# A change to a kernel

A Trainium2 kernel in raw Bass. Each change is traced through the code before it is run; then its result is given, and at the end why.

## The inputs

From the reference program:

~~~python
kernel_name = 'mk_gnn_resnorm_d2_gnn_r8_81a827'
~~~

The reference program's inputs, by name, type and shape:

~~~text
x: float32 [6250, 128]
src: int32 [100000]
dst: int32 [100000]
edge_attr_128: float32 [100000, 128]
edge_type_100: int32 [100000]
L0_gnn_fc_w: float32 [512, 128]
L0_gnn_attn: float32 [100, 4, 128]
L1_gnn_W: float32 [128, 128]
L1_gnn_b: float32 [128]
L1_gnn_a1_w: float32 [128]
L1_gnn_a1_b: float32 [1]
L1_gnn_a2_w: float32 [128]
L1_gnn_a2_b: float32 [1]
~~~

## The kernel

This version passes the check below. Parts that the changes do not touch are left out, as marked.

~~~python
from contextlib import ExitStack
import concourse.bass as bass
from concourse import mybir
ALU = mybir.AluOpType
ACT = mybir.ActivationFunctionType
AX = mybir.AxisListType
F32 = mybir.dt.float32
BF16 = mybir.dt.bfloat16
I32 = mybir.dt.int32
U16 = mybir.dt.uint16
F16 = mybir.dt.float16
P = 128
N = 6250
E = 100000
NP = P * -(-N // P)
BN = 122
BMUL, BSHIFT = 2149, 18
NS = -(-N // BN)
NX = NS * BN
NLAST = N - (NS - 1) * BN
PMAIN = 112
CHUNKS = [(q, min(q + 8, NS)) for q in range(0, NS, 8)]
EARLY = 32
RUNS = [(0, EARLY)] + [c for c in CHUNKS if c[0] >= EARLY]
BY_DVE = [q for q in range(NS) if (q % 4 == 3 if q < EARLY else q % 2 == 1)]
BY_ACT = [q for q in range(NS) if q not in BY_DVE]
HC = 4
HCHUNKS = NS // HC
TG = 4
GE = TG * P
G0 = 4 * -(-E // (4 * GE))
EP = G0 * GE
T0 = G0 * TG
HALF = T0 // 2
G1 = 8 * -(-(G0 + NS) // 8)
G1_LEAST = 8 * -(-G0 // 8)
T1 = G1 * TG
W = 64
NREL, NH = 100, 4
D4 = NH * P
SLOTS = 4
S1 = 8
LAG = 5
AHEAD = 5
D1 = 4
HROW = P + 2
HX = P + 3
OROW = P + 1
BIG = 1.0e30
SLOPE0, SLOPE1, EPS = 0.2, 0.01, 1e-5
J = 32
PARTS3 = 3
RSLOTS = 4
RLAG = 3
CH = -(-T1 // P)
TS = CH * P * P
TRASH = 2 * TS
MAX_PASSES = max(-(-NP // W), GE // J)
PASS_IN = 16 * TG * G0 // SLOTS
PASS_SC = 16 * G0 // SLOTS
PAIR_BITS = 10
def build(nc, x, x_t, e, src_pg, dst_pg, dst_g, rel_g, fcT, attn, WT, Wn, b, a1, a1b, a2, a2b, out):
    with ExitStack() as ctx:
        def sb(name, shape, dt=F32):
            return ctx.enter_context(nc.sbuf_tensor(name, shape, dt))
        def sem(name):
            return ctx.enter_context(nc.semaphore(name))
        def sems(name, n):
            return [sem(f"{name}{i}") for i in range(n)]
        base_dram = nc.dram_tensor("base_dram", (2, G0), I32).ap()
        table = nc.dram_tensor("sorted_edges", (TRASH + NS * J, 1), F32).ap()
        h_dram = nc.dram_tensor("h_rows", (NX, HROW), F32).ap()
        loc_dram = nc.dram_tensor("sorted_sources", (TS // GE, GE), BF16).ap()
# ... lines 74 to 103 left out
        pk = sb("pk", [P, G0, TG], I32)
# ... lines 105 to 107 left out
        left = sb("left", [NS, G0])
        spot_m = sb("spot_m", [NS, G0])
        spot_i = sb("spot_i", [NS, G0], I32)
        blk_odd = sb("blk_odd", [NS, 1], I32)
        side = sb("side", [NS, 1])
        trash = sb("trash", [NS, 1])
# ... lines 114 to 145 left out
        xg = room[:, 0:rows_end].rearrange("p (s u k) -> p s u k", s=SLOTS, u=TG)
        e_sb = room[:, rows_end:e_end].rearrange("p (s u k) -> p s u k", s=SLOTS, u=TG)
        msg = room[:, e_end:].rearrange("p (s u k) -> p s u k", s=2, u=TG)
        rel_sb = sb("rel_sb", [NREL, 2, GE], I32)
        rel_abs = sb("rel_abs", [NREL, GE])
        rel_oh = sb("rel_oh", [NREL, 2, GE], BF16)
        pks = sb("pks", [P, SLOTS, TG], I32)
        boh = sb("boh", [P, 2, TG, NS])
        joh = sb("joh", [P, 2, TG, J])
        runs = sb("runs", [NS, SLOTS, J])
        ridx = sb("ridx", [NS, SLOTS], I32)
        w_sb = sb("w_sb", [P, 2, 2, D4])
        z = sb("z", [P, 2, 2, D4])
        y = sb("y", [P, 2, 2, D4])
        hs = sb("hs", [P, TG, D4 // 2])
        doh = sb("doh", [P, 2, TG, W])
        idx1 = sb("idx1", [P, S1, TG], I32)
# ... lines 163 to 186 left out
        hg = [hg_all[:, k, :, :] for k in range(S1)]
# ... lines 188 to 200 left out
        sd = y_flat[:, 0:CH * P].bitcast(I32)
        ssf = y_high[:, 0:CH * P]
        s1_rest = accT[:, 0:G1]
        both = z_flat[:, 0:CH * P].bitcast(I32)
# ... lines 205 to 209 left out
        before = accT[0:NS, 2 * GE:2 * GE + T0]
# ... lines 211 to 221 left out
        FP = [ctx.enter_context(nc.psum_tensor(f"FP{i}", [P, 2, 512], F32)) for i in range(2)]
        WP = [ctx.enter_context(nc.psum_tensor(f"WP{i}", [P, 512], F32)) for i in range(2)]
        def turned(q):
            return FP[q // HC % 2][0:BN, 0, q % HC * P:(q % HC + 1) * P]
        def h_raw(q):
            bank = (FP[q // HC % 2][0:BN, 1, :], WP[q // HC % 2][0:BN, :])[q % HC // 2]
            return bank[:, q % 2 * HX:(q % 2 + 1) * HX]
        EPS_T = ctx.enter_context(nc.psum_tensor("EP", [P, 512], F32))
        AP_ = ctx.enter_context(nc.psum_tensor("AP", [P, 512], F32))
        def rows_of(k):
            return FP[k % 2][:, 0, :]
        def back_of(k):
            return (EPS_T[:, 0:2 * TG * PARTS3], FP[0][:, 1, 0:2 * TG * PARTS3])[k % 2]
        def sums_of(k):
            return (AP_[:, 0:OROW], FP[1][:, 1, 0:OROW])[k % 2]
# ... lines 237 to 271 left out
        e_in = sems("e_in", SLOTS)
        rel_in = sems("rel_in", 2)
        xg_in = sems("xg_in", SLOTS)
        sc_in = sems("sc_in", SLOTS)
# ... lines 276 to 282 left out
        r_copied = sem("r_copied")
        t_sum = sem("t_sum")
        t_turned = sem("t_turned")
        pool_turn = sem("pool_turn")
        sp_turn = sem("sp_turn")
        dve_turn = sem("dve_turn")
        pk_ready = sem("pk_ready")
        rel_absd = sem("rel_absd")
        rel_ready = sem("rel_ready")
        f_done = sem("f_done")
        w_done = sem("w_done")
        w_copied = sem("w_copied")
        z_done = sem("z_done")
        y_done = sem("y_done")
        hs_done = sem("hs_done")
        msg_ready = sem("msg_ready")
        doh_ready = sem("doh_ready")
        agg_done = sem("agg_done")
        acc_done = sem("acc_done")
        s_passes = sem("s_passes")
        s_count = sem("s_count")
        pass_sems = (*e_in, *rel_in, pk_ready, rel_absd, rel_ready, f_done, w_done,
                     w_copied, z_done, y_done, hs_done, msg_ready, doh_ready, agg_done, acc_done,
                     boh_ready, joh_ready, x_added, r_done, r_copied)
        pass_end = sem("pass_end")
        meet_turn = sem("meet_turn")
        pass_go = sem("pass_go")
        win_step = sem("win_step")
# ... lines 311 to 321 left out
        n_x1 = sem("n_x1")
# ... lines 323 to 338 left out
        g_in = sems("g_in", S1)
        i1_ready = sem("i1_ready")
# ... lines 341 to 344 left out
        s_dec = sem("s_dec")
# ... lines 346 to 355 left out
        step_done = sem("step_done")
# ... lines 357 to 360 left out
        NLOADS = 12
        def pass_count(eng):
            eng.wait_ge(s_passes, 1)
            return eng.value_load(passes[0:1, 0:1], min_val=1, max_val=MAX_PASSES)
        def group_count(eng):
            eng.wait_ge(s_count, 1)
            return eng.value_load(more_groups[0:1, 0:1], min_val=0, max_val=G1 - G1_LEAST)
        def meet(eng, p):
            eng.sem_inc(pass_end, 1)
            eng.wait_ge(pass_go, p + 1)
            eng.sem_inc(meet_turn, 1)
        block = ctx.enter_context(nc.Block())
        @block.sync
        def _(sp):
# ... lines 375 to 399 left out
            def group(g, k, lead):
                if not lead:
                    sp.wait_ge(f_done, 2 * (g - SLOTS + 1))
                sp.dma_start(e_sb[:, k % SLOTS, :, :],
                             e[bass.ds(g * P, P), :].rearrange("p (u k) -> p u k", u=TG)).then_inc(e_in[k % SLOTS], 16)
                if k >= 2 or not lead:
                    sp.wait_ge(rel_absd, g - 1)
                sp.dma_start(rel_sb[:, k % 2, :],
                             rel_g[bass.ds(g, 1), :].to_broadcast([NREL, GE])).then_inc(rel_in[k % 2], 16)
            with sp.Fori(0, pass_count(sp)) as p:
                for k in range(SLOTS):
# ... lines 411 to 413 left out
                for k in range(SLOTS):
                    sp.wait_ge(sc_in[k], PASS_SC * (p + 1))
                    sp.sem_inc(sp_turn, 1)
                sp.wait_ge(pass_end, 4)
# ... lines 418 to 424 left out
            def sources(g, k, lead):
                if not lead:
                    sp.wait_ge(mT_ready, g - RSLOTS + 1)
                sp.dma_start(loc_row[:, k % RSLOTS, :],
                             loc_dram[bass.ds(g, 1), :].to_broadcast([P, GE])).then_inc(loc_in[k % RSLOTS], 16)
            for c in range(HCHUNKS):
                sp.wait_ge(n_hb, HC * (c + 1))
# ... lines 432 to 456 left out
        @block.gpsimd
        def _(pool):
            pool.iota(iota_i[:, :], pattern=[[1, 2 * P]], base=0, channel_multiplier=0).then_inc(s_iota, 1)
            pool.iota(iota_ci[:, :], pattern=[[0, 1]], base=0, channel_multiplier=1).then_inc(s_iota, 1)
            pool.wait_ge(s_filled, 16)
            def group(g, k, lead):
                pool.wait_ge(pk_ready, g + 1)
                if not lead:
                    pool.wait_ge(x_added, g - SLOTS + 1)
                pool.sem_inc(pool_turn, 1)
                for u in range(TG):
                    pool.indirect_dma_start(xg[:, k, u, 0:P], None, x[:, :], bass.IndirectOffsetOnAxis(
                        ap=pks[:, k, u:u + 1], axis=0)).then_inc(xg_in[k], 16)
            def scatter(g, k, lead):
                pool.wait_ge(r_copied, 2 * g + 2)
                if k:
                    pool.wait_ge(sc_in[k - 1], PASS_SC * p + 16 + (g - k) * 4)
                elif not lead:
                    pool.wait_ge(sc_in[SLOTS - 1], PASS_SC * p + g * 4)
                pool.sem_inc(pool_turn, 1)
                pool.indirect_dma_start(table[:, :], bass.IndirectOffsetOnAxis(ap=ridx[:, k:k + 1], axis=0),
                                        runs[:, k, :], None).then_inc(sc_in[k], 16)
            with pool.Fori(0, pass_count(pool)) as p:
                for k in range(SLOTS):
                    group(k, k, True)
                    if k >= RLAG:
                        scatter(k - RLAG, k - RLAG, True)
# ... lines 484 to 488 left out
                for k in range(SLOTS):
                    pool.wait_ge(xg_in[k], PASS_IN * (p + 1))
                meet(pool, p)
            pool.memset(o_all, 0.0).then_inc(o_zero, 1)
            for c in range(HCHUNKS):
                pool.wait_ge(n_hb, HC * (c + 1))
                pool.dma_start(h_dram.rearrange("(b p) k -> p b k", p=BN)[PMAIN:BN, HC * c:HC * (c + 1), :],
                               h_sb[PMAIN:BN, HC * c:HC * (c + 1), 0:HROW]).then_inc(h_small, 16)
            pool.wait_ge(h_out, 16 * HCHUNKS)
            pool.wait_ge(h_small, 16 * HCHUNKS)
            def group1(g, k, lead):
                pool.wait_ge(i1_ready, g + 1)
                if not lead:
                    pool.wait_ge(step_done, g - S1 + 5)
                pool.sem_inc(pool_turn, 1)
                for u in range(TG):
                    pool.indirect_dma_start(hg[k][:, u, :], None, h_dram[:, :], bass.IndirectOffsetOnAxis(
                        ap=idx1[:, k, u:u + 1], axis=0)).then_inc(g_in[k], 16)
            more = group_count(pool)
            for k in range(S1):
                group1(k, k, True)
            for g in range(S1, G1_LEAST - S1):
                group1(g, g % S1, False)
            with pool.Fori(G1_LEAST - S1, pool.snap(more + (G1_LEAST - S1 + 1)), S1) as i:
                for k in range(S1):
                    group1(i + k, k, False)
            for q0, q1 in CHUNKS:
                full = min(q1, NS - 1)
                pool.wait_ge(fin_act, sum(q < q1 for q in BY_ACT))
                pool.wait_ge(fin_dve, sum(q < q1 for q in BY_DVE))
                pool.dma_start(out[q0 * BN:full * BN, :].rearrange("(b p) k -> p b k", p=BN)[PMAIN:BN, :, :],
                               xn[PMAIN:BN, q0:full, :]).then_inc(out_small, 16)
            pool.wait_ge(out_small, 16 * len(CHUNKS))
        @block.scalar
        def _(act):
# ... lines 524 to 529 left out
                nc.scalar.activation(pair_gap, pair_b, ACT.Abs, bias=neg_row[:, m:m + 1]).then_inc(s_gap, 1)
                act.wait_ge(s_gap, m // 2 + 1)
                if m >= 5:
                    act.wait_ge(s_picked, m - 3)
                nc.scalar.activation(in_pair[2 + m // 2 % 2], pair_gap, ACT.Relu, bias=1.0,
                                     scale=-1.0).then_inc(s_member_act, 1)
            def numbers(g, k, lead):
                if not lead:
                    act.wait_ge(xg_in[k], PASS_IN * p + 16 * TG + (g - k - SLOTS) * 16)
                nc.scalar.activation(pks[:, k, :], pk[:, bass.ds(g, 1), :].rearrange("p o k -> p (o k)"),
                                     ACT.Copy).then_inc(pk_ready, 1)
            def relation(g, k, lead):
                act.wait_ge(rel_in[k % 2], 16 + (g - k % 2) * 8)
                if not (lead and k == 0):
                    act.wait_ge(rel_ready, g)
                nc.scalar.activation(rel_abs[:, :], rel_sb[:, k % 2, :], ACT.Abs,
                                     bias=neg_col[0:NREL, :]).then_inc(rel_absd, 1)
                act.wait_ge(rel_absd, g + 1)
                if k >= 2 or not lead:
                    act.wait_ge(w_done, TG * (g - 1))
                nc.scalar.activation(rel_oh[:, k % 2, :], rel_abs[:, :], ACT.Relu, bias=1.0,
                                     scale=-1.0).then_inc(rel_ready, 1)
            def copy(g, k, lead, u):
                act.wait_ge(w_done, TG * g + u + 1)
                if u % 2 == 0 and not (lead and 2 * k + u // 2 < 2):
                    act.wait_ge(z_done, 2 * g + u // 2 - 1)
                nc.scalar.activation(w_sb[:, u // 2, u % 2, :], WP[u % 2][:, :], ACT.Copy).then_inc(w_copied, 1)
            def blocks(g, k, lead):
                if k >= 2 or not lead:
                    act.wait_ge(r_done, g - 1)
                for u in range(TG):
                    ins = nc.scalar.activation(boh[:, k % 2, u, :],
                                               onehot[:, :, bass.ds(g * TG + u, 1)].rearrange("p b o -> p (b o)"),
                                               ACT.Identity, bias=0.0, scale=pay[:, bass.ds(g * TG + u, 1)])
                ins.then_inc(boh_ready, 1)
            def compact(g, k, lead):
                act.wait_ge(r_done, g + 1)
                if not lead:
                    act.wait_ge(sc_in[k], PASS_SC * p + 16 + (g - k - SLOTS) * 4)
                nc.scalar.activation(runs[:, k, :], EPS_T[0:NS, 0:J], ACT.Copy).then_inc(r_copied, 1)
                nc.scalar.activation(ridx[:, k:k + 1], spot_i[:, bass.ds(g, 1)], ACT.Copy).then_inc(r_copied, 1)
            def step(g, k, lead, left=SLOTS):
                blocks(g, k, lead)
                copy(g, k, lead, 0)
                copy(g, k, lead, 1)
                if left > 1:
                    relation(g + 1, (k + 1) % SLOTS, lead and k < SLOTS - 1)
                copy(g, k, lead, 2)
                if left > 2:
                    numbers(g + 2, (k + 2) % SLOTS, lead and k < SLOTS - 2)
                copy(g, k, lead, 3)
                compact(g, k, lead)
            with act.Fori(0, pass_count(act)) as p:
                numbers(0, 0, True)
                numbers(1, 1, True)
                relation(0, 0, True)
                for k in range(SLOTS):
                    step(k, k, True)
                for g in range(SLOTS, G0 - SLOTS):
                    step(g, g % SLOTS, False)
                for k in range(SLOTS):
                    step(G0 - SLOTS + k, k, False, SLOTS - k)
                act.wait_ge(pk_ready, G0)
                act.wait_ge(rel_ready, G0)
                act.wait_ge(w_copied, TG * G0)
                act.wait_ge(r_copied, 2 * G0)
                meet(act, p)
            for c in range(HCHUNKS + 1):
                if c:
                    act.wait_ge(m_rs, c)
                    for q in range(HC * (c - 1), HC * c):
                        nc.scalar.activation(xn[:, q, :], turned(q), ACT.Identity, bias=nmr[:, q:q + 1],
                                             scale=rstd[:, q:q + 1]).then_inc(n_x1, 1)
                if c < HCHUNKS:
                    run = slice(HC * c, HC * (c + 1))
                    act.wait_ge(m_var, c + 1)
                    nc.scalar.activation(rstd[:, run], mv[:, run, 1], ACT.Sqrt, bias=eps_col[0:BN, :]).then_inc(m_std, 1)
                if c == HCHUNKS // 2:
                    act.wait_ge(t_turned, 1)
                    nc.scalar.activation(both[:, 0:4 * P], EPS_T[:, :], ACT.Copy)
                    nc.scalar.activation(both[:, 4 * P:CH * P], AP_[:, 0:(CH - 4) * P], ACT.Copy).then_inc(t_cast, 1)
            act.wait_ge(s_dec, 1)
            def idx(g, k, lead):
                if not lead:
                    act.wait_ge(g_in[k], 16 * TG + (g - k - S1) * 8)
                nc.scalar.activation(idx1[:, k, :], sd[:, bass.ds(g * TG, TG)], ACT.Copy).then_inc(i1_ready, 1)
            def block_s1(g, k, lead):
                if not lead:
                    act.wait_ge(step_done, g - S1 + 2)
                nc.scalar.activation(mparts[:, k, 0, :], s1_parts[:, bass.ds(g, 1), :].rearrange("p o c -> p (o c)"),
                                     ACT.Copy).then_inc(s1_ready, 1)
            def penalty(g, k, lead):
                act.wait_ge(mT_ready, g + 1)
                if k >= SLOTS or not lead:
                    act.wait_ge(v_done, g - 3)
                nc.scalar.activation(pen[:, k % SLOTS, :], mT[:, k % SLOTS, :], ACT.Identity, bias=neg_big[:, :],
                                     scale=BIG).then_inc(pen_ready, 1)
            def decays(g, k, lead):
                act.wait_ge(m_ready, g + 1)
                if k >= SLOTS or not lead:
                    act.wait_ge(st_ready, g - 3)
                nc.scalar.activation(decay[:, k % SLOTS:k % SLOTS + 1], dm[:, k % SLOTS:k % SLOTS + 1], ACT.Exp).then_inc(decay_ready, 1)
            def probs(g, k, lead):
                act.wait_ge(ed_ready, g + 1)
                if k >= 2 or not lead:
                    act.wait_ge(h_scaled, TG * (g - 1))
                nc.scalar.activation(pr[:, k % 2, :], ed[:, k % 2, :], ACT.Exp).then_inc(pr_ready, 1)
            def scale(g, k, lead):
                act.wait_ge(pr_ready, g + 1)
                for u in range(TG):
                    nc.scalar.activation(hg[k][:, u, 0:P + 1], hg[k][:, u, 0:P + 1], ACT.Identity, bias=0.0,
                                         scale=pr[:, k % 2, u:u + 1]).then_inc(h_scaled, 1)
            def step1(g, k, lead, ahead=True):
                if ahead:
                    penalty(g + 2, (k + 2) % S1, lead and k < S1 - 2)
                if not (lead and k < 2):
                    probs(g - 2, (k - 2) % S1, lead)
                    scale(g - 2, (k - 2) % S1, lead)
                if not (lead and k == 0):
                    decays(g - 1, (k - 1) % S1, lead)
            more = group_count(act)
            tail = act.snap(more + (G1_LEAST - S1))
            for k in range(AHEAD):
                idx(k, k, True)
            act.wait_ge(l1_ready, 1)
            for k in range(AHEAD):
                block_s1(k, k, True)
            penalty(0, 0, True)
            penalty(1, 1, True)
            for k in range(S1):
                idx(k + AHEAD, (k + AHEAD) % S1, k < S1 - AHEAD)
                block_s1(k + AHEAD, (k + AHEAD) % S1, k < S1 - AHEAD)
                step1(k, k, True)
            for g in range(S1, G1_LEAST - 2 * S1):
                idx(g + AHEAD, (g + AHEAD) % S1, False)
                block_s1(g + AHEAD, (g + AHEAD) % S1, False)
                step1(g, g % S1, False)
            with act.Fori(G1_LEAST - 2 * S1, act.snap(more + (G1_LEAST - 2 * S1 + 1)), S1) as i:
                for k in range(S1):
                    idx(i + k + AHEAD, (k + AHEAD) % S1, False)
                    block_s1(i + k + AHEAD, (k + AHEAD) % S1, False)
                    step1(i + k, k, False)
            for k in range(S1):
                if k < S1 - AHEAD:
                    idx(tail + (k + AHEAD), k + AHEAD, False)
                    block_s1(tail + (k + AHEAD), k + AHEAD, False)
                step1(tail + k, k, False, k < S1 - 2)
            for k in range(S1 - 2, S1):
                probs(tail + k, k, False)
                scale(tail + k, k, False)
            decays(tail + (S1 - 1), S1 - 1, False)
# ... lines 681 to 689 left out
        def _(pe):
# ... lines 691 to 721 left out
            def products(g, k, lead, u):
                pair = 2 * g + u // 2
                if u == 0:
                    pe.wait_ge(e_in[k], 16 + (g - k) * 4)
                if u % 2 == 0 and not (lead and 2 * k + u // 2 < 2):
                    pe.wait_ge(z_done, pair - 1)
                mm = pe.matmul(FP[u // 2][:, u % 2, :], e_sb[:, k, u, :], fc_sb[:, :],
                               start=True, stop=True)
                if u % 2 == 1:
                    mm.then_inc(f_done, 1)
                if u == 0:
                    pe.wait_ge(rel_ready, g + 1)
                if not (lead and TG * k + u < 2):
                    pe.wait_ge(w_copied, TG * g + u - 1)
                for j in range(3):
                    mm = pe.matmul(WP[u % 2][:, :], rel_oh[:, k % 2, u * P:(u + 1) * P], at_p[:, j, :],
                                   start=(j == 0), stop=(j == 2))
                mm.then_inc(w_done, 1)
            def aggregate(g, k, lead):
                pe.wait_ge(x_added, g + 1)
                pe.wait_ge(doh_ready, g + 1)
                if not (lead and k == 0):
                    pe.wait_ge(acc_done, g)
                for u in range(TG):
                    mm = pe.matmul(AP_[:, 0:W], msg[:, k % 2, u, :], doh[:, k % 2, u, :], start=(u == 0),
                                   stop=(u == TG - 1))
                mm.then_inc(agg_done, 1)
            def compact(g, k, lead):
                pe.wait_ge(joh_ready, g + 1)
                pe.wait_ge(boh_ready, g + 1)
                if not (lead and k == 0):
                    pe.wait_ge(r_copied, 2 * g)
                for u in range(TG):
                    mm = pe.matmul(EPS_T[0:NS, 0:J], boh[:, k % 2, u, :], joh[:, k % 2, u, :],
                                   start=(u == 0), stop=(u == TG - 1))
                mm.then_inc(r_done, 1)
            def group(g, k, lead):
                products(g, k, lead, 0)
                products(g, k, lead, 1)
                if not (lead and k < 2):
                    aggregate(g - 2, (k - 2) % SLOTS, lead)
                products(g, k, lead, 2)
                products(g, k, lead, 3)
                compact(g, k, lead)
# ... lines 766 to 775 left out
            for c in range(HCHUNKS):
                blocks = range(HC * c, HC * (c + 1))
                if c >= 2:
                    pe.wait_ge(n_x1, HC * (c - 1))
                for q in blocks:
                    mm = pe.transpose(turned(q), accT[:, q * BN:(q + 1) * BN], ident[:, :])
# ... lines 782 to 793 left out
            pe.wait_ge(n_hb, NS)
            pe.wait_ge(t_cast, 1)
            pe.transpose(EPS_T[0:NS, 0:BN], h_sb[:, :, HX - 1], ident[0:BN, 0:BN]).then_inc(n_s1t, 1)
            pe.wait_ge(n_s1c, 1)
            pe.matmul(AP_[:, 0:G1], s1t[:, :], bg[:, :], start=True, stop=True).then_inc(n_s1g, 1)
            pe.wait_ge(l1_ready, 1)
            def rows(g, k, lead):
                pe.wait_ge(g_in[k], 16 * TG + (g - k) * 8)
                if k >= 2 or not lead:
                    pe.wait_ge(v_done, g - 1)
                for u in range(TG):
                    mm = pe.matmul(rows_of(k)[:, u * P:(u + 1) * P], hg[k][:, u, P + 1:P + 2].to_broadcast([P, P]),
                                   ident[:, :], start=True, stop=True)
                return mm
            def back(g, k, lead):
                pe.wait_ge(m_ready, g + 1)
                pe.wait_ge(s1_ready, g + 1)
                if k >= 2 or not lead:
                    pe.wait_ge(sm_read, g - 1)
                for u in range(TG):
                    mm = pe.matmul(back_of(k)[:, u * 2 * PARTS3:(u + 1) * 2 * PARTS3], mT[:, k % SLOTS, u * P:(u + 1) * P],
                                   mparts[:, k, :, :].rearrange("p c a -> p (c a)"), start=True, stop=True)
                return mm
            def attend(g, k, lead):
                pe.wait_ge(spots_ready, g + 1)
                pe.wait_ge(h_scaled, TG * (g + 1))
                if k >= 2 or not lead:
                    pe.wait_ge(st_ready, g - 1)
                for u in range(TG):
                    mm = pe.matmul(sums_of(k), spots[k % 4][:, u, :], hg[k][:, u, 0:P + 1],
                                   start=(u == 0), stop=(u == TG - 1))
                return mm
            def step1(g, k, lead, ahead=True):
                if ahead:
                    rows(g + 2, (k + 2) % S1, lead and k < S1 - 2)
                mm = back(g, k, lead)
                if not (lead and k < 3):
                    mm = attend(g - 3, (k - 3) % S1, lead)
                mm.then_inc(step_done, 1)
            more = group_count(pe)
            tail = pe.snap(more + (G1_LEAST - S1))
            rows(0, 0, True)
            rows(1, 1, True).then_inc(step_done, 1)
            for k in range(S1):
                step1(k, k, True)
# ... lines 839 to 845 left out
            for k in range(S1 - 3, S1):
                attend(tail + k, k, False).then_inc(step_done, 1)
        @block.vector
        def _(dve):
            v = nc.vector
            steps = [0]
            def link(ins):
                steps[0] += 1
                ins.then_inc(dve_step, 1)
                dve.wait_ge(dve_step, steps[0])
# ... lines 856 to 972 left out
            link(v.tensor_scalar(more_groups[:, :], more_groups[:, :], S1.bit_length() - 1, S1.bit_length() - 1,
                                 ALU.arith_shift_right, ALU.logical_shift_left))
            v.tensor_scalar(more_groups[:, :], more_groups[:, :], G1_LEAST, None, ALU.subtract).then_inc(s_count, 1)
            def members_of(m):
                if m >= 4:
                    dve.wait_ge(s_picked, m - 3)
                v.tensor_scalar(in_pair[m // 2 % 2], pair_b, float(m), None, ALU.is_equal).then_inc(s_member, 1)
# ... lines 980 to 1002 left out
            def window(g, k, lead):
                if k >= 2 or not lead:
                    dve.wait_ge(agg_done, g - 1)
                v.tensor_tensor(doh[:, k % 2, :, :],
                                iota_row[:, 0:W].rearrange("p (o w) -> p o w", o=1).to_broadcast([P, TG, W]),
                                dloc[:, bass.ds(g * TG, TG)].rearrange("p (u o) -> p u o", o=1)
                                .to_broadcast([P, TG, W]), ALU.is_equal).then_inc(doh_ready, 1)
            def records(g, k, lead):
                if not (lead and k < 2):
                    dve.wait_ge(r_done, g - 1)
                v.tensor_tensor(joh[:, k % 2, :, :], iota_row[:, 0:J].rearrange("p (o w) -> p o w", o=1)
                                .to_broadcast([P, TG, J]),
                                rank[:, bass.ds(g * TG, TG)].rearrange("p (u o) -> p u o", o=1)
                                .to_broadcast([P, TG, J]), ALU.is_equal).then_inc(joh_ready, 1)
            def accumulate(g, k, lead):
                r = dve.value_load(base_rep[0:1, bass.ds(g, 1)], min_val=0, max_val=NP)
                dve.wait_ge(agg_done, g + 1)
                if not (lead and k == 0):
                    dve.wait_ge(acc_done, g)
                v.tensor_tensor(accT[:, bass.ds(r, W)], accT[:, bass.ds(r, W)], AP_[:, 0:W],
                                ALU.add).then_inc(acc_done, 1)
            def weigh_pair(g, k, lead, h):
                dve.wait_ge(f_done, 2 * g + h + 1)
                dve.wait_ge(w_copied, TG * g + 2 * h + 2)
                if not (lead and k == 0):
                    dve.wait_ge(y_done, g)
                v.tensor_tensor(z[:, h, :, :], FP[h][:, :, :], w_sb[:, h, :, :], ALU.mult).then_inc(z_done, 1)
            def slope(g, k, lead):
                dve.wait_ge(z_done, 2 * g + 2)
                if not (lead and k == 0):
                    dve.wait_ge(hs_done, g)
                v.scalar_tensor_tensor(y[:, :, :, :], z[:, :, :, :], SLOPE0, z[:, :, :, :], ALU.mult,
                                       ALU.max).then_inc(y_done, 1)
            def halve(g, k, lead):
                dve.wait_ge(y_done, g + 1)
                if not (lead and k == 0):
                    dve.wait_ge(msg_ready, g)
                v.tensor_tensor(hs[:, :, :], y_all[:, :, 0:D4 // 2], y_all[:, :, D4 // 2:D4],
                                ALU.add).then_inc(hs_done, 1)
            def finish(g, k, lead):
                dve.wait_ge(hs_done, g + 1)
                if not (lead and k < 2):
                    dve.wait_ge(agg_done, g - 1)
                v.tensor_tensor(msg[:, k % 2, :, :], hs[:, :, 0:P], hs[:, :, P:2 * P],
                                ALU.add).then_inc(msg_ready, 1)
            def add_x(g, k, lead):
                dve.wait_ge(msg_ready, g + 1)
                dve.wait_ge(xg_in[k], PASS_IN * p + 16 * TG + (g - k) * 16)
                dve.sem_inc(dve_turn, 1)
                v.tensor_tensor(msg[:, k % 2, :, :], msg[:, k % 2, :, :], xg[:, k, :, 0:P],
                                ALU.add).then_inc(x_added, 1)
            def group(g, k, lead):
                prev = None if lead and k == 0 else (g - 1, (k - 1) % SLOTS, lead)
                records(g, k, lead)
                weigh_pair(g, k, lead, 0)
                if prev:
                    halve(*prev)
                window(g, k, lead)
                if prev:
                    finish(*prev)
                weigh_pair(g, k, lead, 1)
                if not (lead and k < 2):
                    accumulate(g - 2, (k - 2) % SLOTS, lead)
                if prev:
                    add_x(*prev)
                slope(g, k, lead)
            with dve.Fori(0, pass_count(dve)) as p:
# ... lines 1070 to 1074 left out
                finish(G0 - 1, SLOTS - 1, False)
                add_x(G0 - 1, SLOTS - 1, False)
                accumulate(G0 - 2, SLOTS - 2, False)
                v.tensor_scalar(dloc[:, :], dloc[:, :], float(W), None, ALU.subtract).then_inc(win_step, 1)
                dve.wait_ge(joh_ready, G0)
                v.tensor_scalar(rank[:, :], rank[:, :], float(J), None, ALU.add).then_inc(win_step, 1)
                dve.wait_ge(r_copied, 2 * G0)
                v.tensor_scalar(spot[:, :], spot[:, :], float(J), None, ALU.subtract).then_inc(win_step, 1)
                v.tensor_scalar(left[:, :], left[:, :], float(J), None, ALU.add).then_inc(win_step, 1)
                dve.wait_ge(win_step, 7 * p + 4)
                v.scalar_tensor_tensor(spot_m[:, :], left[:, :], 0.0, spot[:, :], ALU.is_gt,
                                       ALU.mult).then_inc(win_step, 1)
                dve.wait_ge(win_step, 7 * p + 5)
                v.tensor_scalar(spot_i[:, :], spot_m[:, :], trash[:, 0:1], None, ALU.add).then_inc(win_step, 1)
                accumulate(G0 - 1, SLOTS - 1, False)
                dve.wait_ge(acc_done, G0)
                v.tensor_scalar(base_rep, base_rep, W, NP, ALU.add, ALU.min).then_inc(win_step, 1)
                dve.wait_ge(win_step, 7 * p + 7)
                meet(dve, p)
            def moments(first, end):
                for q in range(first, end):
                    ins = v.bn_stats(stats[:, q, :], xn[:, q, :])
                link(ins)
                for q in range(first, end):
                    ins = v.bn_aggr(mv[:, q, :], stats[:, q, :])
                ins.then_inc(n_var, 1)
            def rates(n, run):
                dve.wait_ge(n_std, n)
                link(v.reciprocal(rstd[:, run], rstd[:, run]))
                v.scalar_tensor_tensor(nmr[:, run], mv[:, run, 0], -1.0, rstd[:, run], ALU.mult,
                                       ALU.mult).then_inc(n_rs, 1)
# ... lines 1106 to 1140 left out
            dve.wait_ge(t_cast, 1)
            v.tensor_scalar(sd, both, 8, None, ALU.arith_shift_right).then_inc(s_dec, 1)
            link(v.tensor_scalar(ss, both, 255, P - 1, ALU.bitwise_and, ALU.bitwise_xor))
            dve.wait_ge(s_loc, 1)
# ... lines 1145 to 1158 left out
            def members(g, k, lead):
                dve.wait_ge(loc_in[k % RSLOTS], 16 + (g - k % RSLOTS) * (16 // RSLOTS))
                v.tensor_tensor(mT[:, k % SLOTS, :], loc_row[:, k % RSLOTS, :], WP[1][:, 0:1].to_broadcast([P, GE]),
                                ALU.is_equal).then_inc(mT_ready, 1)
            def update(g, k, lead):
                r = dve.value_load(blk_i[0:1, bass.ds(g, 1)], min_val=0, max_val=NS * OROW)
                dve.wait_ge(step_done, g + 5)
                dve.wait_ge(decay_ready, g + 1)
                if not (lead and k == 0):
                    dve.wait_ge(st_ready, g)
                v.scalar_tensor_tensor(o_all[:, bass.ds(r, OROW)], o_all[:, bass.ds(r, OROW)], decay[:, k % SLOTS:k % SLOTS + 1],
                                       sums_of(k), ALU.mult, ALU.add).then_inc(st_ready, 1)
            def edge_parts(g, k, lead):
                dve.wait_ge(step_done, g + 2)
                v.tensor_reduce(sm[:, :, :], back_of(k).rearrange("p (u c a) -> p u c a", c=2, a=PARTS3), AX.X,
                                ALU.add).then_inc(sm_read, 1)
            def edge_sum(g, k, lead, at):
                dve.wait_ge(sm_read, g + 1)
                v.tensor_tensor(el[:, 0, :], sm[:, :, 0],
                                hg_all[:, bass.ds(at, 1), :, P + 1].rearrange("p o u -> p (o u)"),
                                ALU.add).then_inc(edge_summed, 1)
            def edge_lrelu(g, k, lead):
                dve.wait_ge(edge_summed, g + 1)
                v.scalar_tensor_tensor(el[:, 1, :], el[:, 0, :], SLOPE1, el[:, 0, :], ALU.mult,
                                       ALU.max).then_inc(edge_sloped, 1)
            def edge_shift(g, k, lead):
                dve.wait_ge(edge_sloped, g + 1)
                if k >= 2 or not lead:
                    dve.wait_ge(pr_ready, g - 1)
                v.tensor_tensor(ed[:, k % 2, :], el[:, 1, :], sm[:, :, 1], ALU.subtract).then_inc(ed_ready, 1)
            def maximum(g, k, lead):
                dve.wait_ge(pen_ready, g + 1)
                dve.wait_ge(step_done, g if not lead or k else 1)
                dve.sem_inc(dve_turn, 1)
                v.tensor_tensor_reduce(junk[:, :], pen[:, k % SLOTS, :], rows_of(k), 1.0, -BIG, ALU.add, ALU.max,
                                       vmax[:, :]).then_inc(v_done, 1)
            def max_old(g, k, lead):
                if k >= 1 or not lead:
                    dve.wait_ge(m_ready, g)
                v.tensor_tensor(top_old[:, :], top[:, :], start_b[:, bass.ds(g, 1)].to_broadcast([P, 2]),
                                ALU.min).then_inc(old_ready, 1)
            def max_raw(g, k, lead):
                dve.wait_ge(v_done, g + 1)
                dve.wait_ge(old_ready, g + 1)
                v.scalar_tensor_tensor(top[:, 0:1], vmax[:, :], s1g[:, bass.ds(g, 1)], top_old[:, 0:1], ALU.add,
                                       ALU.max).then_inc(raw_ready, 1)
            def part(at, j):
                return mparts[:, bass.ds(at, 1), 1, j:j + 1].rearrange("p o a -> p (o a)")
            def max_lrelu(g, k, lead, at):
                dve.wait_ge(raw_ready, g + 1)
                v.scalar_tensor_tensor(top[:, 1:2], top[:, 0:1], SLOPE1, top[:, 0:1], ALU.mult, ALU.max)
                v.scalar_tensor_tensor(part(at, 0), top[:, 0:1], SLOPE1, top[:, 0:1], ALU.mult,
                                       ALU.max).then_inc(top_ready, 1)
            def max_rest(g, k, lead, at):
                dve.wait_ge(top_ready, g + 1)
                if k >= SLOTS or not lead:
                    dve.wait_ge(decay_ready, g - 3)
                v.tensor_tensor(rest[:, :], top[:, 1:2], part(at, 0), ALU.subtract)
                v.tensor_tensor(part(at, 1), top[:, 1:2], part(at, 0), ALU.subtract)
                v.tensor_tensor(dm[:, k % SLOTS:k % SLOTS + 1], top_old[:, 1:2], top[:, 1:2], ALU.subtract).then_inc(rest_ready, 1)
            def max_out(g, k, lead, at):
                dve.wait_ge(rest_ready, g + 1)
                v.tensor_tensor(part(at, 2), rest[:, :], part(at, 1), ALU.subtract).then_inc(m_ready, 1)
            dve.wait_ge(s_ssf, 1)
            def spread(g, k, lead):
                v.tensor_tensor(spots[k % 4], WP[0][:, 0:P].rearrange("p (o w) -> p o w", o=1).to_broadcast([P, TG, P]),
                                ssf[:, bass.ds(g * TG, TG)].rearrange("p (u o) -> p u o", o=1)
                                .to_broadcast([P, TG, P]), ALU.is_equal).then_inc(spots_ready, 1)
            def step1(g, k, lead, at, edge_at, ahead=True):
                prev = None if lead and k < 2 else (g - 2, (k - 2) % S1, lead)
                if not (lead and k < LAG):
                    update(g - LAG, (k - LAG) % S1, lead)
                max_old(g, k, lead)
                maximum(g, k, lead)
                if prev:
                    edge_parts(*prev)
                max_raw(g, k, lead)
                if prev:
                    edge_sum(*prev, edge_at)
                max_lrelu(g, k, lead, at)
                if prev:
                    edge_lrelu(*prev)
                max_rest(g, k, lead, at)
                if prev:
                    edge_shift(*prev)
                max_out(g, k, lead, at)
                if ahead:
                    members(g + 2, (k + 2) % S1, lead and k < S1 - 2)
                if prev:
                    spread(*prev)
            dve.wait_ge(o_zero, 1)
            dve.wait_ge(s_blk, 1)
            def weights(q0, q1):
                link(v.tensor_scalar(rstd[:, q0:q1], o_sb[:, q0:q1, P], 1.0e-30, None, ALU.max))
                link(v.reciprocal(rstd[:, q0:q1], rstd[:, q0:q1]))
            def early(j):
                if j == 0:
                    dve.wait_ge(st_ready, tail - LAG + 1)
                    weights(0, EARLY)
                if j < S1 * 2:
# ... lines 1259 to 1290 left out
            for j in range(2 * S1 - 2, 2 * S1):
                last = (tail + j, j % S1, False)
                dve.wait_ge(ed_ready, tail + j)
                edge_parts(*last)
                edge_sum(*last, j % S1)
# ... lines 1296 to 1302 left out
            def average(q0, q1):
                weights(q0, q1)
                for q in range(q0, q1):
                    ins = v.scalar_tensor_tensor(xn[:, q, :], o_sb[:, q, 0:P], rstd[:, q:q + 1], xn[:, q, :],
                                                 ALU.mult, ALU.add)
                link(ins)
                moments(q0, q1)
            def normalise(c):
                q0, q1 = RUNS[c]
                rates(c + 1, slice(q0, q1))
                dve.wait_ge(n_rs, c + 1)
                for q in [q for q in BY_DVE if q0 <= q < q1]:
                    v.tensor_scalar(xn[:, q, :], xn[:, q, :], rstd[:, q:q + 1], nmr[:, q:q + 1], ALU.mult,
                                    ALU.add).then_inc(fin_dve, 1)
# ... lines 1317 to 1321 left out
def kernel(x, src, dst, edge_attr_128, edge_type_100, L0_gnn_fc_w, L0_gnn_attn, L1_gnn_W, L1_gnn_b, L1_gnn_a1_w,
# ... lines 1323 to 1351 left out
    args = [nc.dram_tensor(k, a.shape, mybir.dt.from_np(a.dtype), kind="ExternalInput").ap()
            for k, a in arrays.items()]
    args.append(nc.dram_tensor("out_x2", (N, P), F32, kind="ExternalOutput").ap())
# ... lines 1355 to 1358 left out
~~~

## The check

Each version is built for the chip and then run in the instruction-level simulator with its race detector on. The run must end, and the outputs must be finite and agree with the reference within bounds. A version can fail by a data race, a semaphore race, a deadlock, NaN or inf, wrong values, a read of memory that it has not written, or a refusal by the build. The simulator fills memory that was never written with NaN and refuses most reads of bytes that still belong to an earlier tile. The race detector takes semaphore waits and drains, with what follows from them, as order. Queue order serves between TensorE's matmuls and transposes, except in the row-tile case below; on another engine it does not order a compute instruction's write after an earlier compute instruction's read, whatever the distance. It also counts as data races, when nothing orders them, two engines on one PSUM bank and 32-partition quadrant, reads included; two matmuls from different row tiles of one tiling mode into one bank and quadrant; and two Pool instructions in which different Q7 cores both read or both write the same 16 partitions, the cores being counted from each operand's start partition. A wait on an engine's compute instruction covers its earlier compute instructions. Most reads of SBUF or PSUM bytes last written under another tensor's name are refused, padding included.

## Change 1, to the kernel above

~~~diff
--- before.py
+++ after.py
@@ -42,6 +42,7 @@
 S1 = 8
 LAG = 5
 AHEAD = 5
+I1_FIRST = G1_LEAST - 2 * 8 + AHEAD
 D1 = 4
 HROW = P + 2
 HX = P + 3
@@ -149,11 +150,9 @@
         rel_sb = sb("rel_sb", [NREL, 2, GE], I32)
         rel_abs = sb("rel_abs", [NREL, GE])
         rel_oh = sb("rel_oh", [NREL, 2, GE], BF16)
-        pks = sb("pks", [P, SLOTS, TG], I32)
         boh = sb("boh", [P, 2, TG, NS])
         joh = sb("joh", [P, 2, TG, J])
         runs = sb("runs", [NS, SLOTS, J])
-        ridx = sb("ridx", [NS, SLOTS], I32)
         w_sb = sb("w_sb", [P, 2, 2, D4])
         z = sb("z", [P, 2, 2, D4])
         y = sb("y", [P, 2, 2, D4])
@@ -286,7 +285,6 @@
         pool_turn = sem("pool_turn")
         sp_turn = sem("sp_turn")
         dve_turn = sem("dve_turn")
-        pk_ready = sem("pk_ready")
         rel_absd = sem("rel_absd")
         rel_ready = sem("rel_ready")
         f_done = sem("f_done")
@@ -301,7 +299,7 @@
         acc_done = sem("acc_done")
         s_passes = sem("s_passes")
         s_count = sem("s_count")
-        pass_sems = (*e_in, *rel_in, pk_ready, rel_absd, rel_ready, f_done, w_done,
+        pass_sems = (*e_in, *rel_in, rel_absd, rel_ready, f_done, w_done,
                      w_copied, z_done, y_done, hs_done, msg_ready, doh_ready, agg_done, acc_done,
                      boh_ready, joh_ready, x_added, r_done, r_copied)
         pass_end = sem("pass_end")
@@ -460,21 +458,20 @@
             pool.iota(iota_ci[:, :], pattern=[[0, 1]], base=0, channel_multiplier=1).then_inc(s_iota, 1)
             pool.wait_ge(s_filled, 16)
             def group(g, k, lead):
-                pool.wait_ge(pk_ready, g + 1)
                 if not lead:
                     pool.wait_ge(x_added, g - SLOTS + 1)
-                pool.sem_inc(pool_turn, 1)
+                    pool.sem_inc(pool_turn, 1)
                 for u in range(TG):
                     pool.indirect_dma_start(xg[:, k, u, 0:P], None, x[:, :], bass.IndirectOffsetOnAxis(
-                        ap=pks[:, k, u:u + 1], axis=0)).then_inc(xg_in[k], 16)
+                        ap=pk[:, g, u:u + 1], axis=0)).then_inc(xg_in[k], 16)
             def scatter(g, k, lead):
-                pool.wait_ge(r_copied, 2 * g + 2)
+                pool.wait_ge(r_copied, g + 1)
                 if k:
                     pool.wait_ge(sc_in[k - 1], PASS_SC * p + 16 + (g - k) * 4)
                 elif not lead:
                     pool.wait_ge(sc_in[SLOTS - 1], PASS_SC * p + g * 4)
                 pool.sem_inc(pool_turn, 1)
-                pool.indirect_dma_start(table[:, :], bass.IndirectOffsetOnAxis(ap=ridx[:, k:k + 1], axis=0),
+                pool.indirect_dma_start(table[:, :], bass.IndirectOffsetOnAxis(ap=spot_i[:, g:g + 1], axis=0),
                                         runs[:, k, :], None).then_inc(sc_in[k], 16)
             with pool.Fori(0, pass_count(pool)) as p:
                 for k in range(SLOTS):
@@ -496,10 +493,17 @@
                                h_sb[PMAIN:BN, HC * c:HC * (c + 1), 0:HROW]).then_inc(h_small, 16)
             pool.wait_ge(h_out, 16 * HCHUNKS)
             pool.wait_ge(h_small, 16 * HCHUNKS)
+            pool.wait_ge(s_dec, 1)
             def group1(g, k, lead):
-                pool.wait_ge(i1_ready, g + 1)
                 if not lead:
                     pool.wait_ge(step_done, g - S1 + 5)
+                    pool.sem_inc(pool_turn, 1)
+                for u in range(TG):
+                    pool.indirect_dma_start(hg[k][:, u, :], None, h_dram[:, :], bass.IndirectOffsetOnAxis(
+                        ap=sd[:, g * TG + u:g * TG + u + 1], axis=0)).then_inc(g_in[k], 16)
+            def late_group1(g, k):
+                pool.wait_ge(i1_ready, g - (I1_FIRST - 1))
+                pool.wait_ge(step_done, g - S1 + 5)
                 pool.sem_inc(pool_turn, 1)
                 for u in range(TG):
                     pool.indirect_dma_start(hg[k][:, u, :], None, h_dram[:, :], bass.IndirectOffsetOnAxis(
@@ -507,11 +511,13 @@
             more = group_count(pool)
             for k in range(S1):
                 group1(k, k, True)
-            for g in range(S1, G1_LEAST - S1):
+            for g in range(S1, I1_FIRST):
                 group1(g, g % S1, False)
+            for g in range(I1_FIRST, G1_LEAST - S1):
+                late_group1(g, g % S1)
             with pool.Fori(G1_LEAST - S1, pool.snap(more + (G1_LEAST - S1 + 1)), S1) as i:
                 for k in range(S1):
-                    group1(i + k, k, False)
+                    late_group1(i + k, k)
             for q0, q1 in CHUNKS:
                 full = min(q1, NS - 1)
                 pool.wait_ge(fin_act, sum(q < q1 for q in BY_ACT))
@@ -533,11 +539,6 @@
                     act.wait_ge(s_picked, m - 3)
                 nc.scalar.activation(in_pair[2 + m // 2 % 2], pair_gap, ACT.Relu, bias=1.0,
                                      scale=-1.0).then_inc(s_member_act, 1)
-            def numbers(g, k, lead):
-                if not lead:
-                    act.wait_ge(xg_in[k], PASS_IN * p + 16 * TG + (g - k - SLOTS) * 16)
-                nc.scalar.activation(pks[:, k, :], pk[:, bass.ds(g, 1), :].rearrange("p o k -> p (o k)"),
-                                     ACT.Copy).then_inc(pk_ready, 1)
             def relation(g, k, lead):
                 act.wait_ge(rel_in[k % 2], 16 + (g - k % 2) * 8)
                 if not (lead and k == 0):
@@ -567,7 +568,6 @@
                 if not lead:
                     act.wait_ge(sc_in[k], PASS_SC * p + 16 + (g - k - SLOTS) * 4)
                 nc.scalar.activation(runs[:, k, :], EPS_T[0:NS, 0:J], ACT.Copy).then_inc(r_copied, 1)
-                nc.scalar.activation(ridx[:, k:k + 1], spot_i[:, bass.ds(g, 1)], ACT.Copy).then_inc(r_copied, 1)
             def step(g, k, lead, left=SLOTS):
                 blocks(g, k, lead)
                 copy(g, k, lead, 0)
@@ -575,13 +575,9 @@
                 if left > 1:
                     relation(g + 1, (k + 1) % SLOTS, lead and k < SLOTS - 1)
                 copy(g, k, lead, 2)
-                if left > 2:
-                    numbers(g + 2, (k + 2) % SLOTS, lead and k < SLOTS - 2)
                 copy(g, k, lead, 3)
                 compact(g, k, lead)
             with act.Fori(0, pass_count(act)) as p:
-                numbers(0, 0, True)
-                numbers(1, 1, True)
                 relation(0, 0, True)
                 for k in range(SLOTS):
                     step(k, k, True)
@@ -589,10 +585,9 @@
                     step(g, g % SLOTS, False)
                 for k in range(SLOTS):
                     step(G0 - SLOTS + k, k, False, SLOTS - k)
-                act.wait_ge(pk_ready, G0)
                 act.wait_ge(rel_ready, G0)
                 act.wait_ge(w_copied, TG * G0)
-                act.wait_ge(r_copied, 2 * G0)
+                act.wait_ge(r_copied, G0)
                 meet(act, p)
             for c in range(HCHUNKS + 1):
                 if c:
@@ -609,9 +604,8 @@
                     nc.scalar.activation(both[:, 0:4 * P], EPS_T[:, :], ACT.Copy)
                     nc.scalar.activation(both[:, 4 * P:CH * P], AP_[:, 0:(CH - 4) * P], ACT.Copy).then_inc(t_cast, 1)
             act.wait_ge(s_dec, 1)
-            def idx(g, k, lead):
-                if not lead:
-                    act.wait_ge(g_in[k], 16 * TG + (g - k - S1) * 8)
+            def idx(g, k):
+                act.wait_ge(g_in[k], 16 * TG + (g - k - S1) * 8)
                 nc.scalar.activation(idx1[:, k, :], sd[:, bass.ds(g * TG, TG)], ACT.Copy).then_inc(i1_ready, 1)
             def block_s1(g, k, lead):
                 if not lead:
@@ -649,29 +643,25 @@
                     decays(g - 1, (k - 1) % S1, lead)
             more = group_count(act)
             tail = act.snap(more + (G1_LEAST - S1))
-            for k in range(AHEAD):
-                idx(k, k, True)
             act.wait_ge(l1_ready, 1)
             for k in range(AHEAD):
                 block_s1(k, k, True)
             penalty(0, 0, True)
             penalty(1, 1, True)
             for k in range(S1):
-                idx(k + AHEAD, (k + AHEAD) % S1, k < S1 - AHEAD)
                 block_s1(k + AHEAD, (k + AHEAD) % S1, k < S1 - AHEAD)
                 step1(k, k, True)
             for g in range(S1, G1_LEAST - 2 * S1):
-                idx(g + AHEAD, (g + AHEAD) % S1, False)
                 block_s1(g + AHEAD, (g + AHEAD) % S1, False)
                 step1(g, g % S1, False)
             with act.Fori(G1_LEAST - 2 * S1, act.snap(more + (G1_LEAST - 2 * S1 + 1)), S1) as i:
                 for k in range(S1):
-                    idx(i + k + AHEAD, (k + AHEAD) % S1, False)
+                    idx(i + k + AHEAD, (k + AHEAD) % S1)
                     block_s1(i + k + AHEAD, (k + AHEAD) % S1, False)
                     step1(i + k, k, False)
             for k in range(S1):
                 if k < S1 - AHEAD:
-                    idx(tail + (k + AHEAD), k + AHEAD, False)
+                    idx(tail + (k + AHEAD), k + AHEAD)
                     block_s1(tail + (k + AHEAD), k + AHEAD, False)
                 step1(tail + k, k, False, k < S1 - 2)
             for k in range(S1 - 2, S1):
@@ -750,7 +740,7 @@
                 pe.wait_ge(joh_ready, g + 1)
                 pe.wait_ge(boh_ready, g + 1)
                 if not (lead and k == 0):
-                    pe.wait_ge(r_copied, 2 * g)
+                    pe.wait_ge(r_copied, g)
                 for u in range(TG):
                     mm = pe.matmul(EPS_T[0:NS, 0:J], boh[:, k % 2, u, :], joh[:, k % 2, u, :],
                                    start=(u == 0), stop=(u == TG - 1))
@@ -1078,17 +1068,19 @@
                 v.tensor_scalar(dloc[:, :], dloc[:, :], float(W), None, ALU.subtract).then_inc(win_step, 1)
                 dve.wait_ge(joh_ready, G0)
                 v.tensor_scalar(rank[:, :], rank[:, :], float(J), None, ALU.add).then_inc(win_step, 1)
-                dve.wait_ge(r_copied, 2 * G0)
                 v.tensor_scalar(spot[:, :], spot[:, :], float(J), None, ALU.subtract).then_inc(win_step, 1)
                 v.tensor_scalar(left[:, :], left[:, :], float(J), None, ALU.add).then_inc(win_step, 1)
                 dve.wait_ge(win_step, 7 * p + 4)
                 v.scalar_tensor_tensor(spot_m[:, :], left[:, :], 0.0, spot[:, :], ALU.is_gt,
                                        ALU.mult).then_inc(win_step, 1)
-                dve.wait_ge(win_step, 7 * p + 5)
-                v.tensor_scalar(spot_i[:, :], spot_m[:, :], trash[:, 0:1], None, ALU.add).then_inc(win_step, 1)
                 accumulate(G0 - 1, SLOTS - 1, False)
                 dve.wait_ge(acc_done, G0)
                 v.tensor_scalar(base_rep, base_rep, W, NP, ALU.add, ALU.min).then_inc(win_step, 1)
+                dve.wait_ge(win_step, 7 * p + 6)
+                for k in range(SLOTS):
+                    dve.wait_ge(sc_in[k], PASS_SC * (p + 1))
+                    dve.sem_inc(dve_turn, 1)
+                v.tensor_scalar(spot_i[:, :], spot_m[:, :], trash[:, 0:1], None, ALU.add).then_inc(win_step, 1)
                 dve.wait_ge(win_step, 7 * p + 7)
                 meet(dve, p)
             def moments(first, end):
~~~

### Trace

1. Hunks in order.
- Constant `I1_FIRST = G1_LEAST - 2 * 8 + AHEAD`.
- Buffers `pks` and `ridx` removed.
- Semaphore `pk_ready` removed, also from `pass_sems`.
- Pool `group`: no `pk_ready` wait; the turn only when not lead; offsets from `pk[:, g, u:u+1]`.
- Pool `scatter`: `r_copied` threshold g + 1; offsets from `spot_i[:, g:g+1]`.
- Pool second phase: wait on `s_dec`; `group1` reads `sd`; `late_group1` reads `idx1`, from I1_FIRST on.
- Scalar: `numbers` removed, the `ridx` copy removed, `r_copied` G0 at the end, `idx` only in the dynamic loop and tail.
- PE `compact`: `r_copied` g.
- Vector pass end: the `r_copied` wait removed, `spot_i` written last after `sc_in` waits.

2. Constants. E = 100000 gives G0 = 4·49 = 196, T0 = 784, NS = 52. G1_LEAST = 8·25 = 200, G1 = 8·31 = 248, T1 = 992, CH = 8. I1_FIRST = 200 − 16 + 5 = 189. The name sits below `G1_LEAST` and `AHEAD`, so Python finds both. SBUF use only shrinks.

3. Does `idx` start at 189 and match `late_group1`? The Scalar Fori starts at G1_LEAST − 2·S1 = 184, so its first call is `idx(189, 5)` and `i1_ready` becomes 1. Pool waits `g - (I1_FIRST - 1)` = 1 for g = 189 and takes slot 189 % 8 = 5. For more = 0 the Fori covers 189..196 and the tail (192) covers 197, 198, 199. Pool runs 189..191 statically, then 192..199, whose last wait is 11; eight plus three increments make 11. With more = 8 both sides gain eight. The counts agree.

4. `idx` waits `g_in[k] >= 16*TG + (g-k-S1)*8`. At g = 189, slot 5: 64 + 176·8 = 1472 = 23 groups of 64, which are g = 5, 13, ..., 181. Gather 189 cannot issue before `i1_ready`, so no later increments can fill this count. Pool reached gather 181 without `idx1`, so no cycle appears. The middle case g = 192, slot 0 waits 64 + 184·8 = 1536 = 24 groups, 0..184. Also exact.

5. Is `sd` complete before the early gathers? The Vector line `v.tensor_scalar(sd, both, 8, ...).then_inc(s_dec, 1)` writes it; Pool waits `s_dec >= 1` before `group_count`. The largest early column is 188·4 + 3 = 755, below 1024. Writer and reader use the same view of y. Could something overwrite `sd` while gathers still read it? Scalar itself reads `sd` up to tail + 7, and those `idx` calls wait for gathers g − 8, so the early DMA reads finish no later than reads that already existed.

6. The removed `i1_ready` wait also carried Scalar history to Pool before hg was written. What remains: `h_out` and `h_small` stand behind `n_hb`, `s_dec` stands behind `t_cast`. Scalar work beyond those can be the last `xn` normalisations, which touch `xn`, `nmr`, `rstd` and PSUM; `xn` and `rstd` are used later beside hg and cannot share its bytes. The definition of hg_all is left out, so no further overlap can be tested.

7. Slot reuse of hg: `step_done >= g - 3`. The PE increments once after rows(1) and once per step1, so count g − 3 means step1(g−5), which holds attend(g−8). That matmul waited `h_scaled`, itself behind the Vector reads. Scalar used to see `g_in` through `idx`; now `scale` reads hg after `pr_ready`, from `ed_ready`, from `edge_parts` waiting on `step_done`, from PE `rows` waiting on `g_in`. The order arrives transitively.

8. The pass loop: x gathers. `numbers` carried the wait for `pks` reuse, and `pks` is gone. xg slot reuse: Pool waits `x_added >= g - 3`, so add_x(g−4) is done, which itself waited `xg_in[k]` for gather g−4. For g = 4, slot 0, count 1 covers add_x(0), whose threshold is 64. At g = 195, slot 3, count 192 covers add_x(191). Four DMAs share one semaphore, but only the full 64 is awaited and no fifth can start earlier. In lead groups of later passes `meet` precedes, after Pool's own wait for PASS_IN·(p+1) = 3136(p+1).

9. First pass: who orders the write of `pk`, and earlier users of the xg bytes in `room`, before the first gather? Pool now has `s_filled` and `s_passes` only. The pk writer and the point of `s_passes` lie in left-out lines. SP's loads into `e_sb`, in the same `room`, show no Scalar wait in their printed lines either, so `s_passes` appears to mark room as free. This stays the residual risk; no printed line contradicts it.

10. Is the indirect offset static? `pk[:, g, u:u+1]` and `spot_i[:, g:g+1]` need an integer g. The printed Pool lead loop is a Python range; the rest of the loop is left out, while Scalar's matching loop is a Python range. Both operands are int32 columns in SBUF with one element per partition, as `pks` and `ridx` were. `spot_i` has 52 rows, as `runs` has.

11. Scatter reads `spot_i` column g. Its first writer is Vector in setup; Pool's `r_copied` wait follows Scalar, `r_done`, PE, `joh_ready`, Vector, so that write is ordered. `r_copied` now rises once per group: g + 1 in scatter, g in PE for EPS_T reuse, G0 at Scalar's end. For g = 1 the PE waits 1, the copy of group 0. All three fit.

12. Pass-end overwrite: does any scatter still read `spot_i`? Vector waits all four `sc_in[k] >= PASS_SC*(p+1)`, 784 per pass = 49 scatters of 16. Per slot 196/4 = 49, so that is every scatter. The write follows. The removed `r_copied` wait guarded only Scalar's read of `spot_i`, which no longer exists; `spot`, `left` and `spot_m` are Vector's own.

13. Could those `sc_in` waits hang? By then Vector has issued all `joh_ready`, all accumulations and `base_rep`. PE compact and Scalar compact need `joh`, `boh` and older scatters; Pool's scatters need `r_copied` and older scatters. Nothing needs Vector's meet. SP waits the same values and then `pass_end`.

14. `win_step` by hand, p = 0: dloc 1, rank 2, spot 3, left 4, wait 4, spot_m 5, base_rep 6, wait 6, spot_i 7, wait 7. The wait at 6 covers spot_m's write before spot_i reads it. With p = 1 the waits are 11, 13, 14. No increment was lost.

15. Semaphore clears: `pass_sems` loses only `pk_ready`; `r_copied` is fully waited by Scalar before its meet. `xg_in` and `sc_in` keep cumulative thresholds and are not in the tuple.

16. Weighing. No certain fault appears. The riskiest new access is the scatter's direct read of `spot_i`, closed by `dve.wait_ge(sc_in[k], PASS_SC * (p + 1))`; the weakest evidence is the first-pass ordering of `pk` and xg behind `s_passes`. The forecast is that the version will pass.

Verdict before the run: it passes the check (chance of passing: 80 in 100).

### Result

The version failed with a data race.

~~~text
PsumBankConflict: PSUM bank conflict (core 0): PE WRITE(FP0) and the earlier Activation READ(FP0) both use PSUM bank 0, partitions 0-31, and nothing orders them: the earlier instruction is Activation instruction #2249 and engine PE is only synchronized with Activation instructions through #2245.
Prior Instruction I-13346 : ACT Activation out=[dt.float32@arena_set+20177:[[20384, 122], [1, 128]]] in=[dt.float32@FP0_set+384:[[1024, 122], [1, 128]], dt.float32@nmr_set+51:[[52, 122], [1, 1]], dt.float32@rstd_set+51:[[52, 122], [1, 1]], 0] func=ActivationFunctionType.Identity  update:S[n_x1]++1
Current Instruction I-24848 :  PE Matmult wait:S[g_in0]>=64 out=[dt.float32@FP0_set:[[1024, 128], [1, 128]]] in=[dt.float32@ident_set:[[128, 128], [1, 128]], dt.float32@room_set+129:[[5152, 128], [0, 128]]] start_tensor_calc=True stop_tensor_calc=True tile_size=(128, 128) tile_position=(0, 0) 
~~~

## Trying a fix

The message sets PE's write of FP0, waiting on `g_in0 >= 64`, against Activation #2249, a read of FP0 from offset 384 that raises `n_x1`. The write is `rows(0, 0, True)`. The read normalises block 51: 51 // 4 is 12, an even chunk, so `turned(51)` is FP[0] from column 3 * 128. PE's last printed `n_x1` wait, at c = 12, asks for 44, so blocks 48 to 51 lie beyond it. Before the change, gather 0 waited for `i1_ready` from `idx(0, 0, True)`, which Scalar issued after all of them, and `g_in[0]` carried that to PE. Dropping this wait from `group1` for the early gathers removed the order. PE itself must see all NS = 52 normalisations before its first `rows`. Waiting there serves the bank's actual writer and leaves the direct gathers alone. `rows(1, 1, True)` follows the same wait; EPS_T and AP_ already have `t_cast`.

~~~diff
--- before.py
+++ after.py
@@ -788,4 +788,5 @@
             pe.matmul(AP_[:, 0:G1], s1t[:, :], bg[:, :], start=True, stop=True).then_inc(n_s1g, 1)
             pe.wait_ge(l1_ready, 1)
+            pe.wait_ge(n_x1, NS)
             def rows(g, k, lead):
                 pe.wait_ge(g_in[k], 16 * TG + (g - k) * 8)
~~~

Scalar raises `n_x1` four times in each of 13 chunks, 52 in all, so the new wait covers the last read of FP0 before `rows(0, 0, True)`. Those normalisations need `m_rs` and PE's earlier transposes, not `rows`, so no cycle appears. The gathers' own writes look clear of the four normalisations, since room, xn, nmr and rstd are different operands. What remains is a later fault in the attention loop that this one hid; a pass is likely. Chance of passing: 86 in 100.

The patched version passed the check.

The pass confirms that the missing order was before PE's first `rows`; the patched version was not run on a chip. The wait cures the fault: 52 is the count the last FP[0] reads need. It gives up only an overlap of `rows(0)` with those reads, which share its bank, and keeps the direct reads of `pk`, `sd` and `spot_i`.

## Why change 1 failed

In the check, two engines may not use one PSUM bank and quadrant unordered, reads included; the Trainium skill's PSUM page gives the same rule. Before the change, the `i1_ready` wait protected these lines. `s_dec` does not replace it: the `t_cast` behind it is raised at c = `HCHUNKS // 2` = 6, and the message shows that all of PE's waits together order it only after Activation #2245, four instructions short of the read of block 51. On a chip an overlap raises `PSUM_COLLISION` and spoils reads, and an early matmul would overwrite `turned(51)`. Whether the gather's latency usually hides this is not run.

The trace in hindsight. Step 6 went wrong. It saw that the removed `i1_ready` wait carried Scalar history and that the last normalisations touch "`xn`, `nmr`, `rstd` and PSUM", then tested only SBUF bytes beside hg and let the PSUM operand go. It assumed that the history mattered only to Pool's write of hg. `turned` and `rows_of` both take index 0 of the middle dimension of `FP`, so they share a bank. Comparing the position of `t_cast` (c = 6) with the last normalisations (c = 13) would have shown that `t_cast` does not cover them; that no left-out wait covers them either is known from the message. Step 7 traced PE and Scalar order for hg only, not for the first `rows` write of `FP[0]`. Step 16 therefore named the wrong risks. The counts in steps 2 to 5, 8, 11, 12 and 14 hold on recounting.

To carry over. When a wait on one engine's helper copy is removed, follow its history to every engine that inherited it through later semaphores, and check that another wait orders each later access there that conflicts with what the helper's engine read or wrote before that copy, in SBUF as well as by PSUM bank and quadrant.
